# A change to a kernel

A Trainium2 kernel in Tile. Each change is traced through the code before it is run; then its result is given, and at the end why.

## The kernel

This version passes the check below. Parts that the changes do not touch are left out, as marked.

~~~python
from contextlib import ExitStack
import numpy as np
import concourse.bass as bass
import concourse.tile as tile
from concourse import mybir
from concourse.masks import make_identity
F32 = mybir.dt.float32
F32R = mybir.dt.float32r
BF = mybir.dt.bfloat16
AF = mybir.ActivationFunctionType
ALU = mybir.AluOpType
AX = mybir.AxisListType
PSUM = bass.MemoryType.PSUM
DRAM = bass.MemoryType.DRAM
T = 512
D = 128
NW = 6
WS = 96
HID = 341
CH = [(0, 128), (128, 128), (256, 85)]
BIG = 1.0e30
ISQ8 = 1.0 / float(np.sqrt(8.0))
SQ128 = float(np.sqrt(128.0))
def tables():
    f = np.float32
    half = np.arange(0, 64, 2, dtype=f)
    inv = f(1.0) / f(10000.0) ** (half / f(64))
    t = np.arange(T, dtype=f)
    fr = t[:, None] * inv[None, :]
    base = (half + f(0.4 * 64)) / f(1.4 * 64)
    power = (t - f(T // 2)) / f(32.0)
    sc = base[None, :] ** power[:, None]
    cos, sin = np.cos(fr), np.sin(fr)
    rot = np.stack(
        [
            np.concatenate([cos * sc, cos * sc], 1),
            np.concatenate([-sin * sc, sin * sc], 1),
            np.concatenate([cos / sc, cos / sc], 1),
            np.concatenate([-sin / sc, sin / sc], 1),
        ]
    ).astype(f)
    theta = f(10000.0) ** (-np.arange(0, 8, 2, dtype=f) / f(8))
    fr = t[:, None] * theta[None, :]
    rm = np.concatenate([np.cos(fr), np.sin(fr)], 1).astype(f)
    c, s = rm[:, ::2], rm[:, 1::2]
    rope = np.stack(
        [
            np.concatenate([c, s], 1),
            np.concatenate([-s, c], 1),
            np.concatenate([-c, -s], 1),
            np.concatenate([s, -c], 1),
        ]
    ).astype(f)
    tau = np.arange(64)[:, None]
    kap = np.arange(128)[None, :]
    ok = (kap >= tau) & (kap <= tau + 64)
    m = np.where(ok, 0.0, -BIG).astype(f)
    m0 = np.where(ok & (kap >= 64), 0.0, -BIG).astype(f)
    mask = np.zeros((128, 4, 128), f)
    for p in range(4):
        mask[:64, p] = m0 if p == 0 else m
        mask[64:, p] = m
    return rot, rope, mask.reshape(128, 512)
def bc_row(ap, parts):
    return ap.rearrange("(o d) -> o d", o=1).to_broadcast([parts, ap.shape[0]])
def body(ctx, tc, a):
    nc = tc.nc
    NB = a["x"].shape[0]
    V, S, G, PE = nc.vector, nc.scalar, nc.gpsimd, nc.tensor
    dma = nc.sync.dma_start
    bcp = NW * NB
    const = ctx.enter_context(tc.tile_pool(name="const", bufs=1))
    dram = ctx.enter_context(tc.tile_pool(name="dram", bufs=1, space=DRAM))
    psA = ExitStack()
    pools = [psA.enter_context(tc.tile_pool(name="psA", bufs=4, space=PSUM))]
    def pst(par, nm):
        return pools[0].tile([128, 512], F32, tag=f"ps{par}", name=nm)
    s0d = dram.tile([NB, T, D], F32, name="s0d")
    ident = const.tile([128, 128], F32, name="ident")
    make_identity(nc, ident)
    identb = const.tile([128, 128], BF, name="identb")
    V.tensor_copy(identb, ident)
    mhalf = const.tile([128, 16], F32, name="mhalf")
    G.memset(mhalf, -0.5)
    def layer_stats(pool, src, par, nm):
        st = pool.tile([128, 4, 6], F32, tag=f"st{par}", name=f"st{nm}")
        mv = pool.tile([128, 4, 2], F32, tag=f"mv{par}", name=f"mv{nm}")
        for p in range(4):
            V.bn_stats(st[:, p, :], src[:, p, :])
            V.bn_aggr(mv[:, p, :], st[:, p, :])
        ve = pool.tile([128, 4], F32, tag=f"ve{par}", name=f"ve{nm}")
        V.tensor_scalar(ve, mv[:, :, 1], 1e-5, None, ALU.add)
        rs = pool.tile([128, 4], F32, tag=f"rs{par}", name=f"rs{nm}")
        G.tensor_tensor(rs, ve, mhalf[:, 0:4], ALU.pow)
        return mv, rs
    def normalise(dst, src, mv, rs):
        for p in range(4):
            V.tensor_scalar(dst[:, p, :], src[:, p, :], mv[:, p, 0:1], rs[:, p : p + 1], ALU.subtract, ALU.mult)
    def transpose4(dst, src, par, nm, eng):
        pt = pst(par, nm)
        for p in range(4):
            PE.transpose(pt[:, p * 128 : p * 128 + 128], src(p), ident)
        eng(dst, pt)
    with ExitStack() as st:
        big = st.enter_context(tc.tile_pool(name="big", bufs=1))
        wk = st.enter_context(tc.tile_pool(name="wk", bufs=2))
        winT = big.tile([128, 256], F32, name="winT")
        dma(out=winT, in_=a["w_inT"])
        binb = big.tile([128, 256], F32, name="binb")
        dma(out=binb, in_=bc_row(a["b_in"], 128))
        bab = big.tile([bcp, 2, 128], F32, name="bab")
        dma(out=bab[:, 0, :], in_=bc_row(a["b_a"], bcp))
        dma(out=bab[:, 1, :], in_=bc_row(a["b_b"], bcp))
        woutT = big.tile([128, 2, 128], F32, name="woutT")
        dma(out=woutT, in_=a["w_outT"].rearrange("(k c) h -> c k h", k=2))
        V.tensor_scalar(woutT, woutT, 0.5, None, ALU.mult)
        boutb = big.tile([bcp, 128], F32, name="boutb")
        dma(out=boutb, in_=bc_row(a["b_out"], bcp))
        Z = big.tile([128, 256, WS], F32, name="Z")
        xnTs = []
        for i in range(2):
            t = big.tile([128, 32 + T + 64], F32, name=f"xnTp{i}")
            V.memset(t, 0.0)
            xnTs.append(t)
        for b in range(NB):
            par = b % 2
            xt = wk.tile([128, 4, 128], F32, tag="xA", name=f"xA{b}")
            dma(out=xt, in_=a["x"][b].rearrange("(n p) d -> p n d", p=128))
            mv, rs = layer_stats(wk, xt, 0, f"A{b}")
            xn = wk.tile([128, 4, 128], F32, tag="xnA", name=f"xnA{b}")
# ... lines 131 to 145 left out
        for g in range(26):
            c0 = 5 * g
            n = min(5, 128 - c0)
            tp = wk.tile([128, 2, 5, WS], F32, tag="toep", name=f"toep{g}", bufs=3)
            res = []
            for k, nm in enumerate(("wpad_a", "wpad_b")):
# ... lines 152 to 157 left out
                cv = wk.tile([bcp, 5, WS], F32, tag=f"cv{k}", name=f"cv{g}_{k}")
# ... lines 159 to 164 left out
                th = wk.tile([bcp, 5, WS], F32, tag=f"th{k}", name=f"th{g}_{k}")
# ... lines 166 to 172 left out
        for q in range(WS // 4):
            yt = wk.tile([128, 4, 2, bcp], F32, tag="yt", name=f"yt{q}")
# ... lines 175 to 185 left out
            so = wk.tile([bcp, 4, 128], F32, tag="so", name=f"so{q}")
# ... lines 187 to 191 left out
    wo = const.tile([128, 2, 4, 128], F32, name="wo")
    w1h = const.tile([128, 2, 2 * HID], F32R, name="w1h")
    w1l = const.tile([128, 2, 2 * HID], F32R, name="w1l")
    w2 = const.tile([128, 2, 3, 128], F32, name="w2")
    b1 = const.tile([128, 2, 2, 3], F32, name="b1")
    rot = const.tile([128, 2, 2, 4, 2, 64], F32, name="rot")
    maskb = const.tile([128, 512], BF, name="maskb")
    rope = const.tile([128, 4, 4, 8], F32, name="rope")
    wl1 = const.tile([128, 384], F32, name="wl1")
    bl1 = const.tile([128, 384], F32, name="bl1")
    wol1 = const.tile([128, 128], F32, name="wol1")
    bol1 = const.tile([128, 128], F32, name="bol1")
    wf1 = const.tile([128, 512], F32, name="wf1")
    wf2 = const.tile([128, 4, 128], F32, name="wf2")
    seh = const.tile([128, 512], F32R, name="seh")
    sel = const.tile([128, 512], F32R, name="sel")
    wqd = dram.tile([2, 4, 128, 2, 384], F32R, name="wqd")
    ones2 = const.tile([128, 128], F32R, name="ones2")
    with ExitStack() as st:
        sp = st.enter_context(tc.tile_pool(name="setup", bufs=1))
        onesf = sp.tile([128, 128], F32, name="onesf")
        V.memset(onesf, 1.0)
        V.tensor_copy(ones2, onesf)
        for l in range(2):
            wq = sp.tile([128, 1536], F32, name="wq", tag="wq")
            dma(out=wq, in_=a["wqkv"][l])
            wqh = sp.tile([128, 1536], F32R, name="wqh", tag="wqh")
            V.tensor_copy(wqh, wq)
            wql = sp.tile([128, 1536], F32R, name="wql", tag="wql")
# ... lines 221 to 224 left out
            w1 = sp.tile([128, 2 * HID], F32, name="w1", tag="w1")
# ... lines 226 to 231 left out
            lgb = sp.tile([128, 2], F32, name=f"lgb{l}")
# ... lines 233 to 242 left out
            qkb = sp.tile([128, 2, 64], F32, name=f"qkb{l}")
# ... lines 244 to 246 left out
            qks = sp.tile([128, 2, 64], F32, name=f"qks{l}")
            V.tensor_copy(qks[:, :, 0:32], qkb[:, :, 32:64])
            V.tensor_copy(qks[:, :, 32:64], qkb[:, :, 0:32])
            for i in range(4):
                rt = sp.tile([128, 4, 64], F32, name=f"rt{l}{i}", tag="rt", bufs=2)
# ... lines 252 to 254 left out
        mf = sp.tile([128, 512], F32, name="mf")
        dma(out=mf, in_=a["mask"])
# ... lines 257 to 259 left out
        for i, nm in enumerate("qkv"):
            dma(out=wl1[:, i * 128 : i * 128 + 128], in_=a[f"W{nm}T"])
            dma(out=bl1[:, i * 128 : i * 128 + 128], in_=bc_row(a[f"b{nm}"], 128))
        dma(out=wol1, in_=a["WoT"])
        dma(out=bol1, in_=bc_row(a["bo"], 128))
        dma(out=wf1, in_=a["wf1"])
        dma(out=wf2, in_=a["wf2"].rearrange("(j p) d -> p j d", p=128))
        gx = sp.tile([128, 2], F32, name="gx")
        dma(out=gx[:, 0:1], in_=a["gamma_x"].rearrange("(p o) -> p o", o=1))
        dma(out=gx[:, 1:2], in_=a["gamma_slot"].rearrange("(p o) -> p o", o=1))
        V.tensor_scalar(wf1, wf1, gx[:, 0:1], None, ALU.mult)
        gg = sp.tile([128, 1], F32, name="gg")
        V.tensor_tensor(gg, gx[:, 0:1], gx[:, 1:2], ALU.mult)
        se = sp.tile([128, 4, 128], F32, name="se")
        dma(out=se, in_=a["slots"].rearrange("(n p) d -> p n d", p=128))
        sq = sp.tile([128, 4, 128], F32, name="sesq")
        ss = sp.tile([128, 4], F32, name="sess")
# ... lines 277 to 279 left out
        sr = sp.tile([128, 4], F32, name="sesr")
# ... lines 281 to 284 left out
        seT = sp.tile([128, 512], F32, name="seT")
# ... lines 286 to 289 left out
    pools[0] = ctx.enter_context(tc.tile_pool(name="psB", bufs=2, space=PSUM))
    wk = ctx.enter_context(tc.tile_pool(name="wkB", bufs=2))
    pers = ctx.enter_context(tc.tile_pool(name="pers", bufs=1))
    Vt = pers.tile([128, 4, 17, 16], F32, name="Vt")
    G.memset(Vt, 1.0)
    scr = dram.tile([2, 2, 16, 4, 8, 512], F32R, name="scr")
    nbufs = {
        "s_0": 4, "s_1": 4, "s_a": 5, "s_b": 2, "q_0": 4, "q_1": 4,
        "B_0": 1, "B_1": 1, "h_0": 1, "h_1": 1, "hT_0": 1, "hT_1": 1, "wq_0": 1, "wq_1": 1,
        "rt_0": 1, "rt_1": 1, "kT_0": 1, "kT_1": 1, "qT_0": 1, "qT_1": 1, "vs_0": 1, "vs_1": 1,
        "xi_0": 3, "QS_a": 1, "KS_a": 1, "qk_a": 2, "xT_a": 1, "s1_a": 1, "x1_a": 1, "on_a": 1,
        "D_b": 1, "C_b": 1, "xr_b": 1, "xT_b": 1, "sl_b": 1,
    }
    ow = wk.tile([128, 512], F32, tag="s_a", name="ow", bufs=nbufs["s_a"])
    V.memset(ow, 1.0)
    for i in range(2):
        for k in range(2):
            dma(out=scr[i, k, :, 3].bitcast(F32), in_=ow)
    npsum = {"0": 2, "1": 2, "a": 3, "b": 1}
    cnt = [0]
    def mk(sid, b):
        def tl(shape, tag, dt=F32):
            cnt[0] += 1
            tg = f"{tag}_{sid}"
            return wk.tile(shape, dt, tag=tg, name=f"{tag}{sid}_{b}_{cnt[0]}", bufs=nbufs.get(tg, 2))
        def pt_(nm):
            cnt[0] += 1
            return pools[0].tile([128, 512], F32, tag=f"ps{sid}", name=f"{nm}{sid}_{b}_{cnt[0]}", bufs=npsum[sid])
        def quad(src, nm):
            pt = pt_(nm)
            for p in range(4):
                PE.transpose(pt[:, p * 128 : p * 128 + 128], src(p), ident)
            return pt
        def split(pt, tag):
            t = tl([128, 2, 512], tag, F32R)
            S.copy(t[:, 0, :], pt)
            V.tensor_tensor(t[:, 1, :], pt, t[:, 0, :].bitcast(F32), ALU.subtract)
            return t
        return tl, pt_, quad, split
    def mm3(out, lh, ll, rh, rl, start=True, stop=True):
        PE.matmul(out, lh, rh, start=start, stop=False)
        PE.matmul(out, lh, rl, start=False, stop=False)
        PE.matmul(out, ll, rh, start=False, stop=stop)
    def load_x(tl, b, tag):
        x = tl([128, 4, 128], tag)
        dma(out=x, in_=a["x"][b].rearrange("(n p) d -> p n d", p=128))
        return x
    def layer(b, l, xf):
        sid = str(l)
        tl, pt_, quad, split = mk(sid, b)
        def shift(src):
            h = tl([128, 4, 128], "h")
            dma(out=h[:, :, 0:64], in_=src[:, :, 0:64])
            dma(out=h[1:128, :, 64:128], in_=src[0:127, :, 64:128])
            dma(out=h[0:1, 1:4, 64:128], in_=src[127:128, 0:3, 64:128])
            G.memset(h[0:1, 0, 64:128], 0.0)
            return h
        h = shift(xf)
        hT = split(quad(lambda p: h[:, p, :], "hT"), "hT")
        oT = tl([128, 4, 512], "B")
        for c in range(4):
# ... lines 351 to 354 left out
            v = tl([128, 4, 128], "v")
            for p in range(4):
                pq = pt_("pq")
                cs = slice(p * 128, p * 128 + 128)
                mm3(pq[:, 0:384], hT[:, 0, cs], hT[:, 1, cs], wq[:, 0, :], wq[:, 1, :])
                S.copy(v[:, p, :], pq[:, 256:384])
                q3 = pq[:, 0:256].rearrange("t (g d) -> t g d", g=4)
                sq = tl([128, 4, 64], "q")
                S.activation(sq, q3, AF.Square)
                V.tensor_reduce(ss[:, p, :], sq, AX.X, ALU.add)
                t1 = tl([128, 2, 2, 64], "q")
# ... lines 366 to 374 left out
                G.tensor_tensor(
# ... lines 376 to 378 left out
            vs = tl([128, 4, 128], "vs")
            G.memset(vs[0:64, 0, :], 0.0)
            dma(out=vs[0:64, 1:4, :], in_=v[64:128, 0:3, :])
            dma(out=vs[64:128, :, :], in_=v[0:64, :, :])
            ssf = ss.rearrange("t p g -> t (p g)")
            V.tensor_scalar(ssf, ssf, 1e-24, None, ALU.max)
            y = tl([128, 4, 4], "y")
            G.tensor_tensor(y.rearrange("t p g -> t (p g)"), ssf, mhalf, ALU.pow)
            G.tensor_tensor(rt[:, :, 2:4, :], rt[:, :, 2:4, :], y[:, :, 2:4, None].to_broadcast([128, 4, 2, 64]), ALU.mult)
            qT = tl([128, 512], "qT")
            S.copy(qT, quad(lambda p: rt[:, p, 0:2, :].rearrange("t g d -> t (g d)"), "qT"))
            kT = tl([128, 512], "kT")
            S.copy(kT, quad(lambda p: rt[:, p, 2:4, :].rearrange("t g d -> t (g d)"), "kT"))
            o = tl([128, 4, 2, 64], "s")
            for hh in range(2):
                r0 = 64 * hh
                sc = pt_("sc")
                s4 = sc.rearrange("t (p k) -> t p k", p=4)
                PE.matmul(sc, identb, maskb, start=True, stop=False)
                for u in range(8):
# ... lines 399 to 406 left out
                m = tl([128, 4], "m")
                V.tensor_reduce(m, s4, AX.X, ALU.max)
                nb_ = tl([128, 4], "nb")
                V.scalar_tensor_tensor(nb_, m, -1.0, y[:, :, hh], ALU.mult, ALU.mult)
                pr = tl([128, 4, 128], "s")
                sums = tl([128, 4], "sums")
                for p in range(4):
                    S.activation(pr[:, p, :], s4[:, p, :], AF.Exp, bias=nb_[:, p : p + 1], scale=y[:, p, hh : hh + 1], accum_out=sums[:, p : p + 1])
                prT = tl([128, 512], "s")
                S.copy(prT, quad(lambda p: pr[:, p, :], "prT"))
                ri = tl([128, 4], "ri")
                V.reciprocal(ri, sums)
                po = pt_("po")
                for u in range(8):
                    q0 = 64 * (u % 2)
                    PE.matmul(
                        po[q0 : q0 + 64, (u // 2) * 64 : (u // 2) * 64 + 64],
                        prT[:, 64 * u : 64 * u + 64],
                        (v if u % 2 else vs)[:, u // 2, r0 : r0 + 64],
                        start=True, stop=True,
                    )
                V.tensor_tensor(
                    o[:, :, hh, :], po[:, 0:256].rearrange("t (p d) -> t p d", p=4),
                    ri[:, :, None].to_broadcast([128, 4, 64]), ALU.mult,
                )
            S.copy(oT[:, c, :], quad(lambda p: o[:, p].rearrange("t h d -> t (h d)"), "oT"))
        pw = pt_("pw")
        for p in range(4):
            for c in range(4):
                PE.matmul(pw[:, p * 128 : p * 128 + 128], oT[:, c, p * 128 : p * 128 + 128], wo[:, l, c, :], start=(c == 0), stop=(c == 3))
        V.tensor_tensor(xf, xf, pw.rearrange("t (p d) -> t p d", p=4), ALU.add)
        h = shift(xf)
        mv, rs = layer_stats(wk, h, f"_{sid}", f"C{b}{l}")
        normalise(h, h, mv, rs)
        hnT = split(quad(lambda p: h[:, p, :], "hnT"), "hT")
        hh = tl([128, 3, 512], "B")
        G.memset(hh[64:128, 2, :], 1.0)
        for j, (r, n) in enumerate(CH):
            pg = pt_("pg")
            cs = slice(HID + r, HID + r + n)
            mm3(pg[:n], w1h[:, l, cs], w1l[:, l, cs], hnT[:, 0, :], hnT[:, 1, :])
# ... lines 448 to 451 left out
            mm3(pa[:n], w1h[:, l, cs], w1l[:, l, cs], hnT[:, 0, :], hnT[:, 1, :])
            V.scalar_tensor_tensor(hh[:n, j, :], pa[:n], b1[:n, l, 0, j : j + 1], gl[:n], ALU.add, ALU.mult)
        pw = pt_("pw2")
        for p in range(4):
            for j, (r, n) in enumerate(CH):
                n1 = 86 if j == 2 else n
                PE.matmul(pw[:, p * 128 : p * 128 + 128], hh[:n1, j, p * 128 : p * 128 + 128], w2[:n1, l, j, :], start=(j == 0), stop=(j == 2))
        V.tensor_tensor(xf, xf, pw.rearrange("t (p d) -> t p d", p=4), ALU.add)
        return xf
    def first(b):
        tl = mk("0", b)[0]
        x = load_x(tl, b, "xi")
        mv, rs = layer_stats(wk, x, "_0", f"B{b}")
        normalise(x, x, mv, rs)
        return layer(b, 0, x)
    def second(b, g0):
        tl, pt_, quad, split = mk("a", b)
        x = load_x(tl, b, "s")
        s0 = tl([128, 4, 128], "s")
        dma(out=s0, in_=s0d[b].rearrange("(n p) d -> p n d", p=128))
        th = tl([128, 4, 128], "s")
        S.activation(th, g0, AF.Tanh, scale=0.5)
        V.scalar_tensor_tensor(th, th, 1.0, g0, ALU.add, ALU.mult)
        G.tensor_tensor(th, th, s0, ALU.mult)
        x1 = tl([128, 4, 128], "x1")
        V.scalar_tensor_tensor(x1, th, 0.5, x, ALU.mult, ALU.add)
        mv, rs = layer_stats(wk, x1, "_a", f"D{b}")
        xn1 = tl([128, 4, 128], "s")
# ... lines 480 to 487 left out
        xr = mk("b", b)[0]([128, 4, 129], "xr")
        G.memset(xr[:, :, 128:129], 1.0)
        for p in range(4):
            V.tensor_scalar(xr[:, p, 0:128], xn1[:, p, :], rr[:, p : p + 1], None, ALU.mult)
        xnT = tl([128, 512], "xT")
        S.copy(xnT, quad(lambda p: xn1[:, p, :], "xnT"))
        qk = [tl([128, 4, 128], "qk") for _ in range(2)]
        for p in range(4):
# ... lines 496 to 514 left out
        sc_ = scr[b % 2]
        QS = tl([128, 4, 512], "QS", F32R)
        KS = tl([128, 4, 512], "KS", F32R)
        for i in range(2):
# ... lines 519 to 523 left out
            for j, t in enumerate((hi, lo, hi) if i else (hi, hi, lo)):
                dma(out=sc_[i, :, j].bitcast(F32), in_=t.bitcast(F32))
            G.dma_start(out=(KS if i else QS), in_=sc_[i].rearrange("(G g) j r t -> (g j r) G t", G=4))
        mx = tl([128, 4, 4, 4], "mx")
        for G_ in range(4):
            for qt in range(4):
                for g in range(4):
                    sc = pt_("s1")
                    PE.matmul(sc, QS[32 * g : 32 * g + 24, G_, qt * 128 : qt * 128 + 128], KS[32 * g : 32 * g + 24, G_, :], start=True, stop=True)
                    V.tensor_reduce(mx[:, qt, G_, g : g + 1], sc, AX.X, ALU.max)
        pm = pt_("pm")
        for qt in range(4):
# ... lines 536 to 540 left out
        dma(out=sc_[0, :, 3, 0, :].bitcast(F32), in_=mh.bitcast(F32))
        dma(out=sc_[0, :, 3, 1, :].bitcast(F32), in_=ml.bitcast(F32))
        G.dma_start(out=QS, in_=sc_[0].rearrange("(G g) j r t -> (g j r) G t", G=4))
        on = tl([128, 4, 4, 4, 8], "on")
        for G_ in range(4):
            pv = pt_("pv")
            for kt in range(4):
                for g in range(4):
                    sc = pt_("s2")
                    PE.matmul(sc, KS[32 * g : 32 * g + 26, G_, kt * 128 : kt * 128 + 128], QS[32 * g : 32 * g + 26, G_, :], start=True, stop=True)
                    e = tl([128, 512], "s")
                    S.activation(e, sc, AF.Exp, scale=ISQ8)
                    PE.matmul(
                        pv[32 * g : 32 * g + 32, :], Vt[:, kt, 4 * G_ + g : 4 * G_ + g + 2, :].rearrange("t h r -> t (h r)"), e,
                        start=(kt == 0), stop=(kt == 3),
                    )
            ou = tl([128, 512], "s")
            S.copy(ou, pv)
            pu4 = quad(lambda p: ou[:, p * 128 : p * 128 + 128], "pu").rearrange("t (p g r) -> t p g r", p=4, g=4)
            ri = tl([128, 4, 4], "ri1")
            V.reciprocal(ri, pu4[:, :, :, 8])
            V.tensor_tensor(on[:, :, G_], pu4[:, :, :, 0:8], ri[:, :, :, None].to_broadcast([128, 4, 4, 8]), ALU.mult)
        o5 = on.rearrange("t p a g (i e) -> t p (a g) i e", e=2)
        t1 = tl([128, 4, 16, 2, 4], "s")
        t2 = tl([128, 4, 16, 2, 4], "s")
        for k_, t in ((0, t1), (1, t2)):
# ... lines 567 to 571 left out
        ao = tl([128, 4, 128], "s")
        G.tensor_tensor(ao.rearrange("t p c -> t (p c)"), t1.rearrange("t p h a i -> t (p h a i)"), t2.rearrange("t p h a i -> t (p h a i)"), ALU.add)
        aoT = tl([128, 512], "xT")
        S.copy(aoT, quad(lambda p: ao[:, p, :], "aoT"))
# ... lines 576 to 580 left out
        tl, pt_, quad, split = mk("b", b)
        xrT = split(quad(lambda p: xr[:, p, 0:128], "xrT"), "xT")
        mc = tl([128, 4], "mc")
        for st_ in range(4):
            pl = pt_("plT")
            cs = slice(st_ * 128, st_ * 128 + 128)
            mm3(pl, seh[:, cs], sel[:, cs], xrT[:, 0, :], xrT[:, 1, :])
            V.tensor_reduce(mc[:, st_ : st_ + 1], pl, AX.X, ALU.max)
        def neg_rows(m, nm):
            pm = pt_(nm)
            for k_ in range(4):
                PE.matmul(pm[0:1, k_ * 128 : k_ * 128 + 128], m[:, k_ : k_ + 1], ident, start=True, stop=True)
            rh = tl([1, 512], "s", F32R)
            S.activation(rh, pm[0:1], AF.Copy, scale=-1.0)
            rl = tl([1, 512], "s", F32R)
            V.scalar_tensor_tensor(rl, pm[0:1], -1.0, rh.bitcast(F32), ALU.mult, ALU.subtract)
            return rh, rl
        rh, rl = neg_rows(mc, "pmc")
        mr = tl([128, 4], "mr")
        Dx = tl([128, 4, 512], "D")
        for p in range(4):
            pl = pt_("pl")
            cs = slice(p * 128, p * 128 + 128)
            mm3(pl, xrT[:, 0, cs], xrT[:, 1, cs], seh, sel)
            V.tensor_reduce(mr[:, p : p + 1], pl, AX.X, ALU.max)
            PE.matmul(pl, ones2[0:1, :], rh, start=False, stop=False, skip_group_check=True)
            PE.matmul(pl, ones2[0:1, :], rl, start=False, stop=True, skip_group_check=True)
            S.activation(Dx[:, p, :], pl, AF.Exp)
        rh, rl = neg_rows(mr, "pmr")
        Cx = tl([128, 4, 512], "C")
        for st_ in range(4):
            pl = pt_("plT2")
            cs = slice(st_ * 128, st_ * 128 + 128)
            mm3(pl, seh[:, cs], sel[:, cs], xrT[:, 0, :], xrT[:, 1, :], stop=False)
            PE.matmul(pl, ones2[0:1, :], rh, start=False, stop=False)
            PE.matmul(pl, ones2[0:1, :], rl, start=False, stop=True)
            S.activation(Cx[:, st_, :], pl, AF.Exp)
        sl = tl([128, 4, 128], "sl")
        for s2 in range(2):
            psl = pt_("psl")
            for i in range(2):
                st_ = 2 * s2 + i
                for p in range(4):
                    PE.matmul(psl[:, i * 129 : i * 129 + 129], Dx[:, p, st_ * 128 : st_ * 128 + 128], xr[:, p, :], start=(p == 0), stop=(p == 3))
            rc = tl([128, 2], "rc")
            V.reciprocal(rc, psl[:, 0:258].rearrange("s (i d) -> s i d", i=2)[:, :, 128])
            for i in range(2):
                S.activation(sl[:, 2 * s2 + i, :], psl[:, i * 129 : i * 129 + 128], AF.Copy, scale=rc[:, i : i + 1])
        slT = tl([128, 512], "s")
        S.copy(slT, quad(lambda p: sl[:, p, :], "slT"))
        hf_ = tl([128, 4, 512], "D")
        for j in range(4):
            ph = pt_("ph")
            PE.matmul(ph, wf1[:, j * 128 : j * 128 + 128], slT, start=True, stop=True)
            S.activation(hf_[:, j, :], ph, AF.Gelu)
        prx = tl([128, 4, 129], "xr")
        G.memset(prx[:, :, 128:129], 1.0)
        pp = pt_("pp")
        for st_ in range(4):
            for j in range(4):
                PE.matmul(pp[:, st_ * 128 : st_ * 128 + 128], hf_[:, j, st_ * 128 : st_ * 128 + 128], wf2[:, j, :], start=(j == 0), stop=(j == 3))
        S.copy(prx[:, :, 0:128], pp.rearrange("s (a d) -> s a d", a=4))
        xo = tl([128, 4, 128], "sl")
        for s2 in range(2):
# ... lines 645 to 660 left out
        dma(out=a["out"][b].rearrange("(n p) d -> p n d", p=128), in_=xo)
    f, g = {}, {}
    for it in range(NB + 2):
        if 0 <= it - 2 < NB:
            second(it - 2, g.pop(it - 2))
        if 0 <= it - 1 < NB:
            g[it - 1] = layer(it - 1, 1, f.pop(it - 1))
        if it < NB:
            f[it] = first(it)
def arrays_of(inputs):
    g = lambda n: np.ascontiguousarray(np.asarray(inputs[n]))
    tr = lambda n: np.ascontiguousarray(np.asarray(inputs[n]).T)
    rot, rope, mask = tables()
    def wpad(n):
        w = np.asarray(inputs[n])
        return np.pad(w.reshape(w.shape[0], w.shape[2]), ((0, 0), (96, 96)))
    return {
        "x": g("L0_attn_x"),
        "w_inT": tr("L0_attn_w_in"),
        "b_in": g("L0_attn_b_in"),
        "wpad_a": wpad("L0_attn_w_a"),
        "b_a": g("L0_attn_b_a"),
        "wpad_b": wpad("L0_attn_w_b"),
        "b_b": g("L0_attn_b_b"),
        "w_outT": tr("L0_attn_w_out"),
        "b_out": g("L0_attn_b_out"),
        "wqkv": np.ascontiguousarray(g("L0_ffn_wqkv").reshape(2, 128, 3, 4, 128).transpose(0, 1, 3, 2, 4)).reshape(2, 128, 1536),
        "q_scale": g("L0_ffn_q_scale"),
        "k_scale": g("L0_ffn_k_scale"),
        "wo": g("L0_ffn_wo"),
        "ln_g": g("L0_ffn_ln_g"),
        "ln_b": g("L0_ffn_ln_b"),
        "w1": g("L0_ffn_w1"),
        "b1": g("L0_ffn_b1"),
        "w2": g("L0_ffn_w2"),
        "b2": g("L0_ffn_b2"),
        "WqT": tr("L1_attn_Wq"),
        "bq": g("L1_attn_bq"),
        "WkT": tr("L1_attn_Wk"),
        "bk": g("L1_attn_bk"),
        "WvT": tr("L1_attn_Wv"),
        "bv": g("L1_attn_bv"),
        "WoT": tr("L1_attn_Wo"),
        "bo": g("L1_attn_bo"),
        "gamma_x": g("L1_ffn_gamma_x"),
        "gamma_slot": g("L1_ffn_gamma_slot"),
        "slots": g("L1_ffn_slot_embeds").reshape(512, 128),
        "wf1": g("L1_ffn_w1"),
        "wf2": g("L1_ffn_w2"),
        "rot": rot,
        "rope": rope,
        "mask": mask,
    }
def program(arrays):
    import concourse.bacc as bacc
    nc = bacc.Bacc("TRN2", target_bir_lowering=False, num_devices=1)
    a = {}
    named = {}
    for k, v in arrays.items():
        named[f"in_{k}_dram"] = v
        a[k] = nc.dram_tensor(f"in_{k}_dram", v.shape, mybir.dt.from_np(v.dtype), kind="ExternalInput").ap()
    a["out"] = nc.dram_tensor("out_0_dram", arrays["x"].shape, F32, kind="ExternalOutput").ap()
    with tile.TileContext(nc) as tc, ExitStack() as ctx:
        body(ctx, tc, a)
    return nc, named
def kernel(**inputs):
    from concourse.bass_utils import run_bass_kernel_spmd
    nc, named = program(arrays_of(inputs))
    r = run_bass_kernel_spmd(nc, [named], core_ids=[0])
    return r.results[0]["out_0_dram"]
~~~

## The check

Each version is built for the chip and then run in the instruction-level simulator with its race detector on. The run must end, and the outputs must be finite and agree with the reference within bounds. A version can fail by a data race, a semaphore race, a deadlock, NaN or inf, wrong values, a read of memory that it has not written, or a refusal by the build. The simulator fills memory that was never written with NaN and refuses most reads of bytes that still belong to an earlier tile. Tile gives a tile its slot at its first write; tiles of one tag take their slots in the order in which the code first writes them, while other ready work may be reordered; a deadlock over slots is found when the kernel is built.

## Change 1, to the kernel above

~~~diff
--- before.py
+++ after.py
@@ -21,6 +21,11 @@
 BIG = 1.0e30
 ISQ8 = 1.0 / float(np.sqrt(8.0))
 SQ128 = float(np.sqrt(128.0))
+DBG = True
+LTOT = 98.0
+ATOT = 152.0
+MTOT = 36.0
+PLAN = [("L0", 0.0, 1.0), ("L0b", 1.03, 1.0), ("L1", 2.06, 1.0), ("M", 2.16, 0.85)]
 def tables():
     f = np.float32
     half = np.arange(0, 64, 2, dtype=f)
@@ -287,36 +292,34 @@
         V.tensor_copy(seh, seT)
         V.tensor_tensor(sel, seT, seh.bitcast(F32), ALU.subtract)
     psA.close()
-    pools[0] = ctx.enter_context(tc.tile_pool(name="psB", bufs=2, space=PSUM))
+    pools[0] = ctx.enter_context(tc.tile_pool(name="psB", bufs=1, space=PSUM))
     wk = ctx.enter_context(tc.tile_pool(name="wkB", bufs=2))
     pers = ctx.enter_context(tc.tile_pool(name="pers", bufs=1))
     Vt = pers.tile([128, 4, 17, 16], F32, name="Vt")
     G.memset(Vt, 1.0)
     scr = dram.tile([2, 2, 16, 4, 8, 512], F32R, name="scr")
     nbufs = {
-        "s_0": 4, "s_1": 4, "s_a": 5, "s_b": 2, "q_0": 4, "q_1": 4,
-        "B_0": 1, "B_1": 1, "h_0": 1, "h_1": 1, "hT_0": 1, "hT_1": 1, "wq_0": 1, "wq_1": 1,
-        "rt_0": 1, "rt_1": 1, "kT_0": 1, "kT_1": 1, "qT_0": 1, "qT_1": 1, "vs_0": 1, "vs_1": 1,
-        "xi_0": 3, "QS_a": 1, "KS_a": 1, "qk_a": 2, "xT_a": 1, "s1_a": 1, "x1_a": 1, "on_a": 1,
-        "D_b": 1, "C_b": 1, "xr_b": 1, "xT_b": 1, "sl_b": 1,
+        "s0": 6, "q0": 6, "B0": 2, "h0": 2, "hT0": 2, "wq0": 2, "rt0": 2, "kT0": 3, "qT0": 3, "vs0": 3, "v0": 3, "xi0": 3,
+        "sa": 6, "QSa": 1, "KSa": 1, "qka": 2, "xTa": 1, "s1a": 1, "x1a": 1, "ona": 1,
+        "sb": 2, "Db": 1, "Cb": 1, "xrb": 1, "xTb": 1, "slb": 1,
     }
-    ow = wk.tile([128, 512], F32, tag="s_a", name="ow", bufs=nbufs["s_a"])
+    npsum = {"pq": 1, "sc": 2, "tr": 2, "s": 2, "pv": 1}
+    ow = wk.tile([128, 512], F32, tag="sa", name="ow", bufs=nbufs["sa"])
     V.memset(ow, 1.0)
     for i in range(2):
         for k in range(2):
             dma(out=scr[i, k, :, 3].bitcast(F32), in_=ow)
-    npsum = {"0": 2, "1": 2, "a": 3, "b": 1}
     cnt = [0]
-    def mk(sid, b):
+    def mk(sid, b, dflt):
         def tl(shape, tag, dt=F32):
             cnt[0] += 1
-            tg = f"{tag}_{sid}"
+            tg = f"{tag}{sid}"
             return wk.tile(shape, dt, tag=tg, name=f"{tag}{sid}_{b}_{cnt[0]}", bufs=nbufs.get(tg, 2))
-        def pt_(nm):
+        def pt_(nm, tag=dflt):
             cnt[0] += 1
-            return pools[0].tile([128, 512], F32, tag=f"ps{sid}", name=f"{nm}{sid}_{b}_{cnt[0]}", bufs=npsum[sid])
-        def quad(src, nm):
-            pt = pt_(nm)
+            return pools[0].tile([128, 512], F32, tag=tag, name=f"{nm}{sid}_{b}_{cnt[0]}", bufs=npsum[tag])
+        def quad(src, nm, tag=dflt):
+            pt = pt_(nm, tag)
             for p in range(4):
                 PE.transpose(pt[:, p * 128 : p * 128 + 128], src(p), ident)
             return pt
@@ -334,9 +337,14 @@
         x = tl([128, 4, 128], tag)
         dma(out=x, in_=a["x"][b].rearrange("(n p) d -> p n d", p=128))
         return x
-    def layer(b, l, xf):
-        sid = str(l)
-        tl, pt_, quad, split = mk(sid, b)
+    def layer(b, l, box):
+        tl, pt_, quad, split = mk("0", b, "tr")
+        if l == 0:
+            xf = load_x(tl, b, "xi")
+            mv, rs = layer_stats(wk, xf, "_0", f"B{b}")
+            normalise(xf, xf, mv, rs)
+            box[b] = xf
+        xf = box[b]
         def shift(src):
             h = tl([128, 4, 128], "h")
             dma(out=h[:, :, 0:64], in_=src[:, :, 0:64])
@@ -345,23 +353,25 @@
             G.memset(h[0:1, 0, 64:128], 0.0)
             return h
         h = shift(xf)
+        yield 4
         hT = split(quad(lambda p: h[:, p, :], "hT"), "hT")
         oT = tl([128, 4, 512], "B")
-        for c in range(4):
+        yield 2
+        def proj(c):
             wq = tl([128, 2, 384], "wq", F32R)
             G.dma_start(out=wq, in_=wqd[l, c])
             ss = tl([128, 4, 4], "ss")
             rt = tl([128, 4, 4, 64], "rt")
-            v = tl([128, 4, 128], "v")
+            v = tl([128, 4, 2, 65], "v")
+            G.memset(v[:, :, :, 64:65], 1.0)
             for p in range(4):
-                pq = pt_("pq")
+                pq = pt_("pq", "pq")
                 cs = slice(p * 128, p * 128 + 128)
                 mm3(pq[:, 0:384], hT[:, 0, cs], hT[:, 1, cs], wq[:, 0, :], wq[:, 1, :])
-                S.copy(v[:, p, :], pq[:, 256:384])
                 q3 = pq[:, 0:256].rearrange("t (g d) -> t g d", g=4)
                 sq = tl([128, 4, 64], "q")
                 S.activation(sq, q3, AF.Square)
-                V.tensor_reduce(ss[:, p, :], sq, AX.X, ALU.add)
+                S.copy(v[:, p, :, 0:64], pq[:, 256:384].rearrange("t (h d) -> t h d", h=2))
                 t1 = tl([128, 2, 2, 64], "q")
                 V.tensor_tensor(
                     t1, pq[:, 0:256].rearrange("t (i h d) -> t i h d", i=2, h=2),
@@ -372,27 +382,35 @@
                     t2, pq[:, 0:256].rearrange("t (i h s d) -> t i h s d", i=2, h=2, s=2)[:, :, :, ::-1, :],
                     rot[:, l, 1, p].rearrange("t i (s d) -> t i s d", s=2)[:, :, None, :, :].to_broadcast([128, 2, 2, 2, 32]), ALU.mult,
                 )
+                V.tensor_reduce(ss[:, p, :], sq, AX.X, ALU.add)
                 G.tensor_tensor(
                     rt[:, p].rearrange("t g d -> t (g d)"), t1.rearrange("t i h d -> t (i h d)"),
                     t2.rearrange("t i h s d -> t (i h s d)"), ALU.add,
                 )
-            vs = tl([128, 4, 128], "vs")
-            G.memset(vs[0:64, 0, :], 0.0)
-            dma(out=vs[0:64, 1:4, :], in_=v[64:128, 0:3, :])
-            dma(out=vs[64:128, :, :], in_=v[0:64, :, :])
+                yield 1.3
+            vs = tl([128, 4, 2, 65], "vs")
+            G.memset(vs[0:64, 0], 0.0)
+            dma(out=vs[0:64, 1:4], in_=v[64:128, 0:3])
+            dma(out=vs[64:128], in_=v[0:64])
             ssf = ss.rearrange("t p g -> t (p g)")
             V.tensor_scalar(ssf, ssf, 1e-24, None, ALU.max)
             y = tl([128, 4, 4], "y")
             G.tensor_tensor(y.rearrange("t p g -> t (p g)"), ssf, mhalf, ALU.pow)
             G.tensor_tensor(rt[:, :, 2:4, :], rt[:, :, 2:4, :], y[:, :, 2:4, None].to_broadcast([128, 4, 2, 64]), ALU.mult)
+            yield 1
             qT = tl([128, 512], "qT")
             S.copy(qT, quad(lambda p: rt[:, p, 0:2, :].rearrange("t g d -> t (g d)"), "qT"))
+            yield 1
             kT = tl([128, 512], "kT")
             S.copy(kT, quad(lambda p: rt[:, p, 2:4, :].rearrange("t g d -> t (g d)"), "kT"))
+            yield 1
+            pj[c] = (qT, kT, v, vs, y)
+        def attend(c):
+            qT, kT, v, vs, y = pj.pop(c)
             o = tl([128, 4, 2, 64], "s")
             for hh in range(2):
                 r0 = 64 * hh
-                sc = pt_("sc")
+                sc = pt_("sc", "sc")
                 s4 = sc.rearrange("t (p k) -> t p k", p=4)
                 PE.matmul(sc, identb, maskb, start=True, stop=False)
                 for u in range(8):
@@ -404,43 +422,55 @@
                         kT[r0 : r0 + 64, 64 * (u - 1) + k0 : 64 * (u + 1)],
                         start=False, stop=(u >= 6),
                     )
+                yield 1.2
                 m = tl([128, 4], "m")
                 V.tensor_reduce(m, s4, AX.X, ALU.max)
                 nb_ = tl([128, 4], "nb")
                 V.scalar_tensor_tensor(nb_, m, -1.0, y[:, :, hh], ALU.mult, ALU.mult)
                 pr = tl([128, 4, 128], "s")
-                sums = tl([128, 4], "sums")
                 for p in range(4):
-                    S.activation(pr[:, p, :], s4[:, p, :], AF.Exp, bias=nb_[:, p : p + 1], scale=y[:, p, hh : hh + 1], accum_out=sums[:, p : p + 1])
+                    S.activation(pr[:, p, :], s4[:, p, :], AF.Exp, bias=nb_[:, p : p + 1], scale=y[:, p, hh : hh + 1])
+                yield 1.5
                 prT = tl([128, 512], "s")
                 S.copy(prT, quad(lambda p: pr[:, p, :], "prT"))
-                ri = tl([128, 4], "ri")
-                V.reciprocal(ri, sums)
+                yield 0.8
                 po = pt_("po")
+                po3 = po[:, 0:260].rearrange("t (p d) -> t p d", p=4)
                 for u in range(8):
                     q0 = 64 * (u % 2)
                     PE.matmul(
-                        po[q0 : q0 + 64, (u // 2) * 64 : (u // 2) * 64 + 64],
+                        po3[q0 : q0 + 64, u // 2, :],
                         prT[:, 64 * u : 64 * u + 64],
-                        (v if u % 2 else vs)[:, u // 2, r0 : r0 + 64],
+                        (v if u % 2 else vs)[:, u // 2, hh, :],
                         start=True, stop=True,
                     )
-                V.tensor_tensor(
-                    o[:, :, hh, :], po[:, 0:256].rearrange("t (p d) -> t p d", p=4),
-                    ri[:, :, None].to_broadcast([128, 4, 64]), ALU.mult,
-                )
+                ri = tl([128, 4], "ri")
+                V.reciprocal(ri, po3[:, :, 64])
+                V.tensor_tensor(o[:, :, hh, :], po3[:, :, 0:64], ri[:, :, None].to_broadcast([128, 4, 64]), ALU.mult)
+                yield 0.8
             S.copy(oT[:, c, :], quad(lambda p: o[:, p].rearrange("t h d -> t (h d)"), "oT"))
+            yield 0.8
+        pj = {}
+        yield from proj(0)
+        for c in range(4):
+            if c < 3:
+                yield from proj(c + 1)
+            yield from attend(c)
         pw = pt_("pw")
         for p in range(4):
             for c in range(4):
                 PE.matmul(pw[:, p * 128 : p * 128 + 128], oT[:, c, p * 128 : p * 128 + 128], wo[:, l, c, :], start=(c == 0), stop=(c == 3))
         V.tensor_tensor(xf, xf, pw.rearrange("t (p d) -> t p d", p=4), ALU.add)
+        yield 4
         h = shift(xf)
-        mv, rs = layer_stats(wk, h, f"_{sid}", f"C{b}{l}")
+        yield 3
+        mv, rs = layer_stats(wk, h, "_0", f"C{b}{l}")
         normalise(h, h, mv, rs)
+        yield 3
         hnT = split(quad(lambda p: h[:, p, :], "hnT"), "hT")
         hh = tl([128, 3, 512], "B")
         G.memset(hh[64:128, 2, :], 1.0)
+        yield 2
         for j, (r, n) in enumerate(CH):
             pg = pt_("pg")
             cs = slice(HID + r, HID + r + n)
@@ -451,21 +481,17 @@
             cs = slice(r, r + n)
             mm3(pa[:n], w1h[:, l, cs], w1l[:, l, cs], hnT[:, 0, :], hnT[:, 1, :])
             V.scalar_tensor_tensor(hh[:n, j, :], pa[:n], b1[:n, l, 0, j : j + 1], gl[:n], ALU.add, ALU.mult)
+            yield 1.5
         pw = pt_("pw2")
         for p in range(4):
             for j, (r, n) in enumerate(CH):
                 n1 = 86 if j == 2 else n
                 PE.matmul(pw[:, p * 128 : p * 128 + 128], hh[:n1, j, p * 128 : p * 128 + 128], w2[:n1, l, j, :], start=(j == 0), stop=(j == 2))
         V.tensor_tensor(xf, xf, pw.rearrange("t (p d) -> t p d", p=4), ALU.add)
-        return xf
-    def first(b):
-        tl = mk("0", b)[0]
-        x = load_x(tl, b, "xi")
-        mv, rs = layer_stats(wk, x, "_0", f"B{b}")
-        normalise(x, x, mv, rs)
-        return layer(b, 0, x)
-    def second(b, g0):
-        tl, pt_, quad, split = mk("a", b)
+        yield 3
+    def second(b, box, xrs, prs):
+        g0 = box.pop(b)
+        tl, pt_, quad, split = mk("a", b, "s")
         x = load_x(tl, b, "s")
         s0 = tl([128, 4, 128], "s")
         dma(out=s0, in_=s0d[b].rearrange("(n p) d -> p n d", p=128))
@@ -475,6 +501,7 @@
         G.tensor_tensor(th, th, s0, ALU.mult)
         x1 = tl([128, 4, 128], "x1")
         V.scalar_tensor_tensor(x1, th, 0.5, x, ALU.mult, ALU.add)
+        yield 3
         mv, rs = layer_stats(wk, x1, "_a", f"D{b}")
         xn1 = tl([128, 4, 128], "s")
         normalise(xn1, x1, mv, rs)
@@ -485,12 +512,15 @@
         rr = tl([128, 4], "rr")
         G.tensor_tensor(rr, nn, mhalf[:, 0:4], ALU.pow)
         V.tensor_scalar(rr, rr, SQ128, None, ALU.mult)
-        xr = mk("b", b)[0]([128, 4, 129], "xr")
+        xr = mk("b", b, "s")[0]([128, 4, 129], "xr")
         G.memset(xr[:, :, 128:129], 1.0)
         for p in range(4):
             V.tensor_scalar(xr[:, p, 0:128], xn1[:, p, :], rr[:, p : p + 1], None, ALU.mult)
+        xrs[b] = xr
+        yield 3
         xnT = tl([128, 512], "xT")
         S.copy(xnT, quad(lambda p: xn1[:, p, :], "xnT"))
+        yield 1
         qk = [tl([128, 4, 128], "qk") for _ in range(2)]
         for p in range(4):
             py = pt_("py")
@@ -512,6 +542,7 @@
                 Vt[:, p, 0:16, 0:8], t1f[:, 256:384].rearrange("t (h i) -> t h i", i=8),
                 t2f[:, 256:384].rearrange("t (h i) -> t h i", i=8), ALU.add,
             )
+            yield 2
         sc_ = scr[b % 2]
         QS = tl([128, 4, 512], "QS", F32R)
         KS = tl([128, 4, 512], "KS", F32R)
@@ -524,6 +555,8 @@
             for j, t in enumerate((hi, lo, hi) if i else (hi, hi, lo)):
                 dma(out=sc_[i, :, j].bitcast(F32), in_=t.bitcast(F32))
             G.dma_start(out=(KS if i else QS), in_=sc_[i].rearrange("(G g) j r t -> (g j r) G t", G=4))
+            yield 3
+        yield 4
         mx = tl([128, 4, 4, 4], "mx")
         for G_ in range(4):
             for qt in range(4):
@@ -531,6 +564,7 @@
                     sc = pt_("s1")
                     PE.matmul(sc, QS[32 * g : 32 * g + 24, G_, qt * 128 : qt * 128 + 128], KS[32 * g : 32 * g + 24, G_, :], start=True, stop=True)
                     V.tensor_reduce(mx[:, qt, G_, g : g + 1], sc, AX.X, ALU.max)
+                    yield 0.7
         pm = pt_("pm")
         for qt in range(4):
             PE.transpose(pm[:16, qt * 128 : qt * 128 + 128], mx[:, qt].rearrange("t a b -> t (a b)"), ident)
@@ -541,25 +575,32 @@
         dma(out=sc_[0, :, 3, 0, :].bitcast(F32), in_=mh.bitcast(F32))
         dma(out=sc_[0, :, 3, 1, :].bitcast(F32), in_=ml.bitcast(F32))
         G.dma_start(out=QS, in_=sc_[0].rearrange("(G g) j r t -> (g j r) G t", G=4))
+        yield 10
         on = tl([128, 4, 4, 4, 8], "on")
         for G_ in range(4):
-            pv = pt_("pv")
+            pv = pt_("pv", "pv")
             for kt in range(4):
+                es = []
                 for g in range(4):
                     sc = pt_("s2")
                     PE.matmul(sc, KS[32 * g : 32 * g + 26, G_, kt * 128 : kt * 128 + 128], QS[32 * g : 32 * g + 26, G_, :], start=True, stop=True)
                     e = tl([128, 512], "s")
                     S.activation(e, sc, AF.Exp, scale=ISQ8)
+                    es.append(e)
+                    yield 0.6
+                for g in range(4):
                     PE.matmul(
-                        pv[32 * g : 32 * g + 32, :], Vt[:, kt, 4 * G_ + g : 4 * G_ + g + 2, :].rearrange("t h r -> t (h r)"), e,
+                        pv[32 * g : 32 * g + 32, :], Vt[:, kt, 4 * G_ + g : 4 * G_ + g + 2, :].rearrange("t h r -> t (h r)"), es[g],
                         start=(kt == 0), stop=(kt == 3),
                     )
             ou = tl([128, 512], "s")
             S.copy(ou, pv)
+            yield 0.5
             pu4 = quad(lambda p: ou[:, p * 128 : p * 128 + 128], "pu").rearrange("t (p g r) -> t p g r", p=4, g=4)
             ri = tl([128, 4, 4], "ri1")
             V.reciprocal(ri, pu4[:, :, :, 8])
             V.tensor_tensor(on[:, :, G_], pu4[:, :, :, 0:8], ri[:, :, :, None].to_broadcast([128, 4, 4, 8]), ALU.mult)
+            yield 0.8
         o5 = on.rearrange("t p a g (i e) -> t p (a g) i e", e=2)
         t1 = tl([128, 4, 16, 2, 4], "s")
         t2 = tl([128, 4, 16, 2, 4], "s")
@@ -571,6 +612,7 @@
                 )
         ao = tl([128, 4, 128], "s")
         G.tensor_tensor(ao.rearrange("t p c -> t (p c)"), t1.rearrange("t p h a i -> t (p h a i)"), t2.rearrange("t p h a i -> t (p h a i)"), ALU.add)
+        yield 3
         aoT = tl([128, 512], "xT")
         S.copy(aoT, quad(lambda p: ao[:, p, :], "aoT"))
         pw = pt_("pwo")
@@ -578,68 +620,9 @@
             PE.matmul(pw[:, p * 128 : p * 128 + 128], aoT[:, p * 128 : p * 128 + 128], wol1, start=True, stop=True)
         s1 = tl([128, 4, 128], "s1")
         V.tensor_tensor(s1, pw.rearrange("t (p d) -> t p d", p=4), bol1[:, None, :].to_broadcast([128, 4, 128]), ALU.add)
-        tl, pt_, quad, split = mk("b", b)
-        xrT = split(quad(lambda p: xr[:, p, 0:128], "xrT"), "xT")
-        mc = tl([128, 4], "mc")
-        for st_ in range(4):
-            pl = pt_("plT")
-            cs = slice(st_ * 128, st_ * 128 + 128)
-            mm3(pl, seh[:, cs], sel[:, cs], xrT[:, 0, :], xrT[:, 1, :])
-            V.tensor_reduce(mc[:, st_ : st_ + 1], pl, AX.X, ALU.max)
-        def neg_rows(m, nm):
-            pm = pt_(nm)
-            for k_ in range(4):
-                PE.matmul(pm[0:1, k_ * 128 : k_ * 128 + 128], m[:, k_ : k_ + 1], ident, start=True, stop=True)
-            rh = tl([1, 512], "s", F32R)
-            S.activation(rh, pm[0:1], AF.Copy, scale=-1.0)
-            rl = tl([1, 512], "s", F32R)
-            V.scalar_tensor_tensor(rl, pm[0:1], -1.0, rh.bitcast(F32), ALU.mult, ALU.subtract)
-            return rh, rl
-        rh, rl = neg_rows(mc, "pmc")
-        mr = tl([128, 4], "mr")
-        Dx = tl([128, 4, 512], "D")
-        for p in range(4):
-            pl = pt_("pl")
-            cs = slice(p * 128, p * 128 + 128)
-            mm3(pl, xrT[:, 0, cs], xrT[:, 1, cs], seh, sel)
-            V.tensor_reduce(mr[:, p : p + 1], pl, AX.X, ALU.max)
-            PE.matmul(pl, ones2[0:1, :], rh, start=False, stop=False, skip_group_check=True)
-            PE.matmul(pl, ones2[0:1, :], rl, start=False, stop=True, skip_group_check=True)
-            S.activation(Dx[:, p, :], pl, AF.Exp)
-        rh, rl = neg_rows(mr, "pmr")
-        Cx = tl([128, 4, 512], "C")
-        for st_ in range(4):
-            pl = pt_("plT2")
-            cs = slice(st_ * 128, st_ * 128 + 128)
-            mm3(pl, seh[:, cs], sel[:, cs], xrT[:, 0, :], xrT[:, 1, :], stop=False)
-            PE.matmul(pl, ones2[0:1, :], rh, start=False, stop=False)
-            PE.matmul(pl, ones2[0:1, :], rl, start=False, stop=True)
-            S.activation(Cx[:, st_, :], pl, AF.Exp)
-        sl = tl([128, 4, 128], "sl")
-        for s2 in range(2):
-            psl = pt_("psl")
-            for i in range(2):
-                st_ = 2 * s2 + i
-                for p in range(4):
-                    PE.matmul(psl[:, i * 129 : i * 129 + 129], Dx[:, p, st_ * 128 : st_ * 128 + 128], xr[:, p, :], start=(p == 0), stop=(p == 3))
-            rc = tl([128, 2], "rc")
-            V.reciprocal(rc, psl[:, 0:258].rearrange("s (i d) -> s i d", i=2)[:, :, 128])
-            for i in range(2):
-                S.activation(sl[:, 2 * s2 + i, :], psl[:, i * 129 : i * 129 + 128], AF.Copy, scale=rc[:, i : i + 1])
-        slT = tl([128, 512], "s")
-        S.copy(slT, quad(lambda p: sl[:, p, :], "slT"))
-        hf_ = tl([128, 4, 512], "D")
-        for j in range(4):
-            ph = pt_("ph")
-            PE.matmul(ph, wf1[:, j * 128 : j * 128 + 128], slT, start=True, stop=True)
-            S.activation(hf_[:, j, :], ph, AF.Gelu)
-        prx = tl([128, 4, 129], "xr")
-        G.memset(prx[:, :, 128:129], 1.0)
-        pp = pt_("pp")
-        for st_ in range(4):
-            for j in range(4):
-                PE.matmul(pp[:, st_ * 128 : st_ * 128 + 128], hf_[:, j, st_ * 128 : st_ * 128 + 128], wf2[:, j, :], start=(j == 0), stop=(j == 3))
-        S.copy(prx[:, :, 0:128], pp.rearrange("s (a d) -> s a d", a=4))
+        yield 2
+        Cx, prx = prs.pop(b)
+        tl, pt_, quad, split = mk("b", b, "s")
         xo = tl([128, 4, 128], "sl")
         for s2 in range(2):
             pu = pt_("puo")
@@ -658,15 +641,105 @@
             G.tensor_tensor(th, th, s1[:, 2 * s2 : 2 * s2 + 2, :], ALU.mult)
             for i in range(2):
                 V.scalar_tensor_tensor(xo[:, 2 * s2 + i, :], th[:, i, :], rc[:, i : i + 1], x1[:, 2 * s2 + i, :], ALU.mult, ALU.add)
+            yield 2
         dma(out=a["out"][b].rearrange("(n p) d -> p n d", p=128), in_=xo)
-    f, g = {}, {}
-    for it in range(NB + 2):
-        if 0 <= it - 2 < NB:
-            second(it - 2, g.pop(it - 2))
-        if 0 <= it - 1 < NB:
-            g[it - 1] = layer(it - 1, 1, f.pop(it - 1))
-        if it < NB:
-            f[it] = first(it)
+        yield 0
+    def moe(b, xrs, prs):
+        xr = xrs.pop(b)
+        tl, pt_, quad, split = mk("b", b, "s")
+        xrT = split(quad(lambda p: xr[:, p, 0:128], "xrT"), "xT")
+        yield 1
+        mc = tl([128, 4], "mc")
+        for st_ in range(4):
+            pl = pt_("plT")
+            cs = slice(st_ * 128, st_ * 128 + 128)
+            mm3(pl, seh[:, cs], sel[:, cs], xrT[:, 0, :], xrT[:, 1, :])
+            V.tensor_reduce(mc[:, st_ : st_ + 1], pl, AX.X, ALU.max)
+            yield 1
+        def neg_rows(m, nm):
+            pm = pt_(nm)
+            for k_ in range(4):
+                PE.matmul(pm[0:1, k_ * 128 : k_ * 128 + 128], m[:, k_ : k_ + 1], ident, start=True, stop=True)
+            rh = tl([1, 512], "s", F32R)
+            S.activation(rh, pm[0:1], AF.Copy, scale=-1.0)
+            rl = tl([1, 512], "s", F32R)
+            V.scalar_tensor_tensor(rl, pm[0:1], -1.0, rh.bitcast(F32), ALU.mult, ALU.subtract)
+            return rh, rl
+        rh, rl = neg_rows(mc, "pmc")
+        yield 2
+        mr = tl([128, 4], "mr")
+        Dx = tl([128, 4, 512], "D")
+        for p in range(4):
+            pl = pt_("pl")
+            cs = slice(p * 128, p * 128 + 128)
+            mm3(pl, xrT[:, 0, cs], xrT[:, 1, cs], seh, sel)
+            V.tensor_reduce(mr[:, p : p + 1], pl, AX.X, ALU.max)
+            PE.matmul(pl, ones2[0:1, :], rh, start=False, stop=False, skip_group_check=True)
+            PE.matmul(pl, ones2[0:1, :], rl, start=False, stop=True, skip_group_check=True)
+            S.activation(Dx[:, p, :], pl, AF.Exp)
+            yield 1.5
+        rh, rl = neg_rows(mr, "pmr")
+        yield 2
+        Cx = tl([128, 4, 512], "C")
+        for st_ in range(4):
+            pl = pt_("plT2")
+            cs = slice(st_ * 128, st_ * 128 + 128)
+            mm3(pl, seh[:, cs], sel[:, cs], xrT[:, 0, :], xrT[:, 1, :], stop=False)
+            PE.matmul(pl, ones2[0:1, :], rh, start=False, stop=False)
+            PE.matmul(pl, ones2[0:1, :], rl, start=False, stop=True)
+            S.activation(Cx[:, st_, :], pl, AF.Exp)
+            yield 1.2
+        sl = tl([128, 4, 128], "sl")
+        for s2 in range(2):
+            psl = pt_("psl")
+            for i in range(2):
+                st_ = 2 * s2 + i
+                for p in range(4):
+                    PE.matmul(psl[:, i * 129 : i * 129 + 129], Dx[:, p, st_ * 128 : st_ * 128 + 128], xr[:, p, :], start=(p == 0), stop=(p == 3))
+            rc = tl([128, 2], "rc")
+            V.reciprocal(rc, psl[:, 0:258].rearrange("s (i d) -> s i d", i=2)[:, :, 128])
+            for i in range(2):
+                S.activation(sl[:, 2 * s2 + i, :], psl[:, i * 129 : i * 129 + 128], AF.Copy, scale=rc[:, i : i + 1])
+            yield 2
+        slT = tl([128, 512], "s")
+        S.copy(slT, quad(lambda p: sl[:, p, :], "slT"))
+        yield 1
+        hf_ = tl([128, 4, 512], "D")
+        for j in range(4):
+            ph = pt_("ph")
+            PE.matmul(ph, wf1[:, j * 128 : j * 128 + 128], slT, start=True, stop=True)
+            S.activation(hf_[:, j, :], ph, AF.Gelu)
+            yield 1
+        prx = tl([128, 4, 129], "xr")
+        G.memset(prx[:, :, 128:129], 1.0)
+        pp = pt_("pp")
+        for st_ in range(4):
+            for j in range(4):
+                PE.matmul(pp[:, st_ * 128 : st_ * 128 + 128], hf_[:, j, st_ * 128 : st_ * 128 + 128], wf2[:, j, :], start=(j == 0), stop=(j == 3))
+        S.copy(prx[:, :, 0:128], pp.rearrange("s (a d) -> s a d", a=4))
+        prs[b] = (Cx, prx)
+        yield 4
+    import heapq
+    box, xrs, prs = {}, {}, {}
+    heap = []
+    TOT = {"L0": LTOT, "L1": ATOT, "M": MTOT}
+    for b in range(NB):
+        for k, (nm, st, ln) in enumerate(PLAN):
+            heap.append([b + st, k, b, nm, ln, 0.0, None])
+    heapq.heapify(heap)
+    while heap:
+        t, k, b, nm, ln, acc, gen = heapq.heappop(heap)
+        if gen is None:
+            gen = {"L0": lambda: layer(b, 0, box), "L0b": lambda: layer(b, 1, box), "L1": lambda: second(b, box, xrs, prs), "M": lambda: moe(b, xrs, prs)}[nm]()
+        try:
+            w = next(gen)
+        except StopIteration:
+            if DBG and b == 0:
+                print(nm, acc)
+            continue
+        tot = TOT[nm[:2]]
+        assert acc + w <= tot * 1.0001, (nm, acc + w)
+        heapq.heappush(heap, [t + w / tot * ln, k, b, nm, ln, acc + w, gen])
 def arrays_of(inputs):
     g = lambda n: np.ascontiguousarray(np.asarray(inputs[n]))
     tr = lambda n: np.ascontiguousarray(np.asarray(inputs[n]).T)
~~~

### Trace

1. Hunks in order.
- New constants `DBG`, `LTOT`, `ATOT`, `MTOT`, `PLAN`.
- Pool `psB` gets `bufs=1`. The `nbufs` keys lose the underscore, and both layers now share sid `"0"`. `npsum` is keyed by purpose: pq 1, sc 2, tr 2, s 2, pv 1.
- `mk` takes a default PSUM tag, and `pt_`/`quad` take an optional one.
- `layer` becomes a generator with `proj(c)` and `attend(c)`. `v`/`vs` become [128,4,2,65] with a ones column. `sums` goes, and `po` uses 260 columns.
- `second` yields, publishes `xrs[b]` and pops `prs[b]`. The four e tiles of a `kt` are made before their four `pv` matmuls.
- `moe` holds the slot code, moved out of `second`.
- A heap drives the generators by virtual time.

2. PSUM size. Each tile is [128,512] F32, one 2 KiB bank. 1+2+2+2+1 = 8 banks, and `psA.close()` precedes the pool. This exactly fills PSUM.

3. SBUF growth against the old tags. s0 is 6 where there were 4+4 (-4 KiB), and q0 is 6 where there were 8 (-2 KiB). kT and qT are 3 against 2 (+2 KiB each). vs is three of 2080 B against two of 2048 B (about +2 KiB), and v is three against four (about -2 KiB). sa adds 2 KiB. The net is about zero, and the default tags of layer 1 disappear. No space refusal is suggested.

4. Do the budgets hold? Layer: 6 + 4*(5.2+3) + 4*(8.6+0.8) + 4+3+3+2+4.5+3 = 95.9, under 98. `second`: 3+3+1+8+6+4+44.8+10+43.6+3+2+4 = 132.4, under 152. `moe`: 1+4+2+6+2+4.8+4+1+4+4 = 32.8, under 36. The assert is quiet. `nm[:2]` maps "L0b" to "L0" and "M" to "M". Heap lists differ in (k, b), so a generator is never compared.

5. Do the dictionaries hold values when popped? `xrs[b]` is set at b+2.06+3/152 = b+2.08, and `moe` starts at b+2.16. `prs[b]` is set at b+2.16+28.8/36*0.85 = b+2.84, and popped at b+2.06+128.4/152 = b+2.905. `box[b]` is finished by L0b at b+2.009, before 2.06. All in order.

6. The ones column. `G.memset(v[:, :, :, 64:65], 1.0)` precedes the DMAs into `vs`. `G.memset(vs[0:64, 0], 0.0)` zeroes both values and ones for the missing block, whose mask is -BIG anyway. `po3[:, :, 64]` is therefore the row sum of the same probabilities. The groups in `po` are single start/stop matmuls. By the Trainium skill's PSUM page, a `first_mm` clears bits, not data, so completed neighbours keep their values. The arithmetic holds.

7. How do two layers interleave? L0 of b=1 starts at t=1, and L0b of b=0 starts at t=1.03. One unit is 1/98, so L0b trails by 2.94 units. Call them A and B. They share every tag with sid 0. This needs NB of at least 2. The shape is not printed, but `b % 2`, three xi buffers and the stage pipeline all point to several batches.

8. Which sid 0 tiles stay live across `proj(c+1)`? Among them is the tuple `pj[c] = (qT, kT, v, vs, y)`. The code is `proj(0)`, `proj(1)`, `attend(0)`, so each layer holds two of each and two layers hold four. Slots: qT, kT, v and vs have three. `y` is absent from `nbufs`, and `nbufs.get(tg, 2)` gives `y0` two. Before the change `y_0` and `y_1` had two each, with one live at a time per layer.

9. Running y by hand. A writes y_A0 at acc 6+5.2 = 11.2. B writes y_B0 at the equivalent of 14.14. A writes y_A1 at 6+8.2+5.2 = 19.4, and B writes y_B1 at 22.34. `attend(0)` of A begins at 22.4. So y_A0 and y_B0 take the two slots, and y_A1 needs one of them back while no attend has been issued in code order.

10. Can the scheduler run A's `attend(0)` ahead, since its data does not come from `proj(1)`? The release of y_A0 needs its last reader, the Exp with `scale=y[:, p, hh : hh + 1]` at hh=1. That Exp first-writes `pr`, tag s0. Tag s0 already orders `prT` of hh=0 before it. That `prT` is `S.copy(prT, quad(...))`, whose PSUM tile is tag `tr`. In `tr`, the code earlier first-writes the kT quad of A's `proj(1)`. That quad transposes `rt[:, p, 2:4, :]`, which `G.tensor_tensor(rt[:, :, 2:4, :], ..., y[:, :, 2:4, None]...)` produces from y_A1.

11. The chain closes: y_A1 waits for a slot; the slot of y_A0 waits for Exp hh=1; this waits in s0 for `prT` hh=0; this waits in `tr` for the kT quad of A1; that waits for y_A1.

12. Could y_B0 free a slot instead? Its last reader is B's own hh=1 Exp. B's `attend(0)` comes later in code, so its `pr` tiles come after A's `prT` hh=0 in s0. The same knot holds it. No spare slot exists, since y's two holders are exactly these.

13. Could an earlier tenant change the picture? By t=1.11 the y tiles of L0 b=0 are finished (it ends at 0.979), so both slots are free before y_A0. That does not add a third slot. The three slots of v tighten similarly: A0, B0, A1 fill them, and B1 must wait for an attend of A.

14. Remaining places. In `second`, four e tiles fit in six sa slots, with the matmuls following at once. `pv` has its own bank, one holder. `moe` first-writes D, C and xr with its own earlier holders finished: the previous `second` ends at b+1.931, before the next `moe` at b+2.16. In `hh`/`oT` of tag B0, two layers hold one each. These close. Layer lines partly left out (mask loops, gl) do not touch y's slot count.

15. Forecast: space, budgets and values look sound. The first fault met is at build, where the two interleaved layers need more `y0` slots than two and the shared `tr` and `s0` orders tie the release to the waiting write. It is certain for NB of at least 2, so a deadlock is expected.

Verdict before the run: it deadlocks (chance of passing: 6 in 100).

### Result

The version deadlocked.

~~~text
DeadlockException: Deadlock detected!
Tile xrb_0_1224_6830 (needed by I-6831, InstMemset from kernel.py::714) is waiting for a slot of tag 'xrb' of pool 'wkB' (bufs=1); all of that tag's slots are held by xrb_0_616_4741.
Tile xi0_3_1280_7105 (needed by I-7106, InstDMACopy from kernel.py::338) is waiting for a slot of tag 'xi0' of pool 'wkB' (bufs=3); all of that tag's slots are held by xi0_0_1_2293, xi0_1_197_3077, xi0_2_588_4625.
Tile v0_0_277_3334 (needed by I-3335, InstMemset from kernel.py::366) is waiting for a slot of tag 'v0' of pool 'wkB' (bufs=3); all of that tag's slots are held by v0_0_225_3174, v0_1_206_3120, v0_1_257_3275.
Tile vs0_0_304_3423 (needed by I-3424, InstMemset from kernel.py::392) is waiting for a slot of tag 'vs0' of pool 'wkB' (bufs=3); all of that tag's slots are held by vs0_0_252_3263, vs0_1_238_3215, vs0_1_290_3375.
Tile wq0_1_341_3586 (needed by I-3587, InstDMACopy from kernel.py::362) is waiting for a slot of tag 'wq0' of pool 'wkB' (bufs=2); all of that tag's slots are held by wq0_0_274_3330, wq0_1_254_3271.
Tile sc0_0_334_3549 (needed by I-3550, InstMatmult from kernel.py::415) is waiting for a slot of tag 'sc' of pool 'psB' (bufs=2); all of that tag's slots are held by sc0_0_318_3473, sc0_1_324_3504.
Tile pq0_1_282_3349 (needed by I-3350, InstMatmult from kernel.py::333) is waiting for a slot of tag 'pq' of pool 'psB' (bufs=1); all of that tag's slots are held by pq0_0_278_3336.
If the tiles on a line above must be live at the same time, raise bufs= for their tag or give some of them another tag.
  line 801, in kernel: nc, named = program(arrays_of(inputs))
  line 796, in program: with tile.TileContext(nc) as tc, ExitStack() as ctx:
~~~

## Trying a fix

Step 13 found this: `v0` has three slots, held by v0_0_225, v0_1_206 and v0_1_257, and v0_0_277 waits. Step 8's count of four covers `vs0` likewise, and pq0_0_278 keeps pq0_1_282 waiting. Steps 9 to 11's `y0` shortage lies behind. Four slots per carried tag are needed.

~~~diff
--- before.py
+++ after.py
@@ -300,6 +300,6 @@
     scr = dram.tile([2, 2, 16, 4, 8, 512], F32R, name="scr")
     nbufs = {
-        "s0": 6, "q0": 6, "B0": 2, "h0": 2, "hT0": 2, "wq0": 2, "rt0": 2, "kT0": 3, "qT0": 3, "vs0": 3, "v0": 3, "xi0": 3,
-        "sa": 6, "QSa": 1, "KSa": 1, "qka": 2, "xTa": 1, "s1a": 1, "x1a": 1, "ona": 1,
+        "s0": 4, "q0": 4, "B0": 2, "h0": 2, "hT0": 2, "wq0": 2, "rt0": 2, "kT0": 4, "qT0": 4, "vs0": 4, "v0": 4, "xi0": 3, "y0": 4,
+        "sa": 5, "QSa": 1, "KSa": 1, "qka": 2, "xTa": 1, "s1a": 1, "x1a": 1, "ona": 1,
         "sb": 2, "Db": 1, "Cb": 1, "xrb": 1, "xTb": 1, "slb": 1,
     }
~~~

Two layers carrying two projections fill four slots, so no write waits for a later attend. The extra 8256 bytes, plus 128 for `y0`, are nearly paid by 8192 from `s0`, `q0` and `sa`. In code order these need four (two per layer), three and, in the printed lines, four (the e tiles). The risks are a tight SBUF total, a left-out line that holds more tiles, and values not yet tested; success is likely. Chance of passing: 84 in 100.

The patched version passed the check.

The run confirms that the patched `nbufs` counts suffice and that the build finds room for them. It tested them together, so no single count is proven needed, and the patched version was not run on a chip. The patch cures the fault: every carried tag has four slots, and the prefetch of `proj(c + 1)` stays. It gives up spare slots in `s0`, `q0` and `sa`. The printed code shows no other place to mend.

## Why change 1 failed

Tiles of one tag are first written in code order, and each takes its slot at its first write. A tag with as many slots as it has tiles live at once in that order does not run short. With fewer, a first write waits for a release, and the build deadlocks only if that release depends on the waiting write. This follows from the stated check. Here `v0_0_277` waits for a release by an `attend`. Batch 1's `attend(0)` needs its `prT` quad, which comes in `tr` after the kT quad of its `proj(1)`. That projection waits for the `pq` slot of `pq0_0_278`, and this slot is freed only after the copy into `v0_0_277`. Before the change a layer carried no projection tiles from one `c` to the next, and each layer had tags and slots of its own.

On a chip. The build stops while the instructions are being ordered, so no program exists and nothing reaches a chip.

The trace in hindsight. The deciding steps were 8 and 10: two live sets per layer, and the shared `tr` order. The tag named as first was wrong.

Step 15: naming the `y0` slots as "The first fault met" is false. No `y0` tile is reported. The write of `y` for batch 1's `proj(1)` lacks its inputs, since that batch still waits for the single `pq` slot.

Step 13 counted v correctly, "A0, B0, A1 fill them", but did not follow the fourth tile into the single `pq` slot. The yield sums 95.9, 132.4 and 32.8 recount correctly.

The result settles that the two layers overlap over several batches. The `y0` shortage with two slots is a sound second knot by the code, not run alone; the patched version has `"y0": 4`.

To carry over. When a loop is software-pipelined and two instances share pool tags, count the live tiles of every tag handed across the stages, including those on default `bufs`. For each tile beyond the slots, follow what its pending write keeps held or unwritten, in SBUF and PSUM tags alike, and ask whether the release that it waits for depends on that.
